# Group-norm attention, 1x1 convolution and gated-precision feed-forward over sixteen images

A Trainium2 kernel in raw Bass, and a series of changes to it. Each change is traced through the code, then its result is given.

The kernel keeps sixteen images in `x` and runs one program per engine, with every order between engines carried by semaphores. `run` walks image slots in two halves: each half is a unit of four heads, and the work on later images (group statistics, projections, splitting into high and low parts, stacking) is done between the scores of the current one. sp issues most DMAs: it copies the split parts into the ring buffers `q_stack` and `k_stack`, writes the negated row maxima into two extra rows of each 64-row half of `q_stack`, and moves heads and inverse denominators. TensorE computes a pass of scores for the maxima and a second pass for the probabilities, rotating over three PSUM banks for each. From the last attention slots on, `refine` runs the two RMS norms, the convolution and the feed-forward part image by image.

## The inputs

The reference program's inputs, by name, type and shape:

~~~text
x: float32 [16, 128, 32, 32]
L0_conv_norm_w: float32 [128]
L0_conv_norm_b: float32 [128]
L0_conv_qkv_w: float32 [384, 128]
L0_conv_qkv_b: float32 [384]
L0_conv_proj_w: float32 [128, 128]
L0_conv_proj_b: float32 [128]
L1_conv_norm1_w: float32 [1, 128, 1, 1]
L1_conv_conv_w: float32 [128, 128]
L1_conv_conv_b: float32 [128]
L1_conv_norm2_w: float32 [1, 128, 1, 1]
L1_conv_ffn_w1: float32 [512, 128]
L1_conv_ffn_b1: float32 [512]
L1_conv_ffn_w2: float32 [128, 512]
L1_conv_ffn_b2: float32 [128]
~~~

## The kernel

This version passes the check below. Parts that the changes do not touch are left out, as marked.

~~~python
import concourse.bass as bass
from concourse import mybir
from contextlib import ExitStack
IMAGES, C, PIXELS = 16, 128, 1024
HEADS, GROUPS, HIDDEN = 8, 32, 512
CH = C // HEADS
HALF = 512
NT = PIXELS // HALF
NK = PIXELS // 128
UNIT_HEADS = 4
UNITS = IMAGES * HEADS // UNIT_HEADS
STEPS = NT * NK
RING = 4
ROWS = 64
MAX_ROW = ROWS - 2
LEAD = 13
BANKS = 3
TILES = 4 * STEPS
GN_EPS, RMS_EPS = 1e-5, 1e-8
STACK_DMAS, ROW_DMAS, HEAD_DMAS, WEIGHT_DMAS = 18, 2, 8, 6
SCALE = 1.0 / CH ** 0.5
HB = HIDDEN // 128
CONV, FIRST = 2, 4
EARLY_X = 3
QUARTER = 256
QK_STEPS = (3, 6, 10, 13)
SIDE_STEPS = ((3, 4, 6, 9, 13, 15), QK_STEPS)
(NORM_W, NORM_B, Q_B, K_B, PROJ_B, RMS1_W, CONV_B, RMS2_W, FFN_B2, V_B, FFN_B1) = range(11)
PARAMS = FFN_B1 + HB
def at_least(eng, sem, value):
    if isinstance(value, int) and value <= 0:
        return
    eng.wait_ge(sem, value)
def settled(eng, sem, value):
    eng.wait_ge(sem, value)
def held(eng, value):
    if not is_number(value):
        eng.compute_val(value)
    return value
def is_number(v):
    return isinstance(v, int)
def score_head(k):
    return 2 * (k // 2) + 1 - k % 2
def images_until(b):
    return min(b + 1, IMAGES) if is_number(b) else b + 1
def is_first(b):
    return is_number(b) and b == 0
def has_image(b):
    return not is_number(b) or 0 <= b < IMAGES
def has_unit(u):
    return not is_number(u) or 0 <= u < UNITS
def one(b):
    return slice(b, b + 1) if is_number(b) else bass.ds(b, 1)
def early(c):
    return is_number(c) and c < 2 - FIRST
def norms(c):
    return has_image(c + CONV) or has_image(c + FIRST)
def build(nc, d):
    fp32, fp32r = mybir.dt.float32, mybir.dt.float32r
    ALU, ACT, AX = mybir.AluOpType, mybir.ActivationFunctionType, mybir.AxisListType
    with ExitStack() as ctx:
        def sb(name, shape, dt=fp32):
            return ctx.enter_context(nc.sbuf_tensor(name, shape, dt))
        def sem(name):
            return ctx.enter_context(nc.semaphore(name))
        x, params = sb("x_sb", [128, IMAGES, PIXELS]), sb("params_sb", [128, PARAMS])
        q_stack = sb("q_stack", [128, RING, NT, 2, HALF], fp32r)
        k_stack = sb("k_stack", [128, RING, 2, PIXELS], fp32r)
        probs = sb("probs", [128, 8, HALF])
# ... lines 70 to 93 left out
        wconv_high, wconv_low = sb("wconv_high", [128, C], fp32r), sb("wconv_low", [128, C], fp32r)
        w1_high, w1_low = q_high[:, 0:HIDDEN], q_low[:, 0:HIDDEN]
        square1, square2, normed2 = k_full[:, :], hid[:, :], q_full[:, :]
        normed1, act1 = k_high[:, :].bitcast(fp32), k_low[:, :].bitcast(fp32)
        act1_high, act1_low, normed2_high, normed2_low = (
            q_stack[:, place, i, :, :].rearrange("p a f -> p (a f)") for place in range(2) for i in range(2))
        old_values = values[:, 0, :, :, :].rearrange("p k h i -> p (k h i)")
        inv_rms1, sums = old_values[:, 0:PIXELS], old_values[:, PIXELS:PIXELS + HALF]
        inv_rms2, w12, result = raw[:, :], inv_den[:, :], attn[:, :]
        def act2(t, m):
            return probs[:, HB * t + m, :]
        averager = sb("averager", [128, 32])
        rms_in, rms_out, mean_eps, eps, neg_halves = (sb(name, [128, 16]) for name in (
            "rms_in", "rms_out", "mean_eps", "eps", "neg_halves"))
        psum = ctx.enter_context(nc.psum_tensor("psum", [128, 8, HALF], fp32))
        acc, misc = psum[:, 6, :], psum[:, 7, :]
        HIDDEN_BANKS, CONV_BANKS, SUMS_BANK, OUT_BANK = (0, 1, 2, 7), (3, 4), 5, 6
        def steps_of(part):
            return {None: range(STEPS), 0: range(2), 1: range(2, 7), 2: range(7, 13), 3: range(13, STEPS)}[part]
        def fills(b):
            return is_number(b) and b == -2
        def qk_bank(b, n):
            return psum[:, n, :] if fills(b) else misc
        weights_in, x_in = sem("weights_in"), [sem(f"x_in{n}") for n in range(EARLY_X)]
        x_rest_in = sem("x_rest_in")
        setup_done, stacks_set = sem("setup_done"), sem("stacks_set")
        stack_in, rows_in = sem("stack_in"), sem("rows_in")
        heads_in, inv_out, inv_in = sem("heads_in"), sem("inv_out"), sem("inv_in")
        stats_ready, gn_stats, gn_mean, gn_mix, gn_group, gn_var = (
            sem("stats_ready"), sem("gn_stats"), sem("gn_mean"), sem("gn_mix"), sem("gn_group"), sem("gn_var"))
        gn_scaled = sem("gn_scaled")
        hid_ready, qk_ready, qk_full, qk_high, split_done = (
            sem("hid_ready"), sem("qk_ready"), sem("qk_full"), sem("qk_high"), sem("split_done"))
        v_ready, v_full = sem("v_ready"), sem("v_full")
        max_ready, max_taken, neg_max_ready, high_ready, parts_ready, rows_ready = (
            sem("max_ready"), sem("max_taken"), sem("neg_max_ready"), sem("high_ready"), sem("parts_ready"),
            sem("rows_ready"))
        scores_ready, probs_ready, pv_done, acc_taken = (
            sem("scores_ready"), sem("probs_ready"), sem("pv_done"), sem("acc_taken"))
        inv_ready, attn_ready, proj_ready, proj_taken = (
            sem("inv_ready"), sem("attn_ready"), sem("proj_ready"), sem("proj_taken"))
        bias_ready, bias_taken = sem("bias_ready"), sem("bias_taken")
        mean_taken = sem("mean_taken")
        gn_step, added = sem("gn_step"), sem("added")
        ffn_weights_in, ffn_setup = sem("ffn_weights_in"), sem("ffn_setup")
        squares1, squares2, sums_ready, sums_taken = (
            sem("squares1"), sem("squares2"), sem("sums_ready"), sem("sums_taken"))
        rms_in_done, mean_ready, rms_ready, rms_stored, inv1_in, inv2_in = (
            sem("rms_in_done"), sem("mean_ready"), sem("rms_ready"), sem("rms_stored"), sem("inv1_in"), sem("inv2_in"))
        weights_rounded, weights_split = sem("weights_rounded"), sem("weights_split")
        normed1_ready, normed2_ready = sem("normed1_ready"), sem("normed2_ready")
        act1_rounded, act1_split, normed2_rounded, normed2_split = (
            sem("act1_rounded"), sem("act1_split"), sem("normed2_rounded"), sem("normed2_split"))
        conv_ready, conv_taken, hidden_ready, act2_ready, ffn_ready, result_ready, result_out = (
            sem("conv_ready"), sem("conv_taken"), sem("hidden_ready"), sem("act2_ready"), sem("ffn_ready"),
            sem("result_ready"), sem("result_out"))
        def run(eng, slot, refine, activate=lambda c: None):
            def image(b, parity):
                for half in range(2):
                    slot(b, parity, half)
            for b in range(-2, 2):
                image(b, b % 2)
            for i in range(1, IMAGES // 2 - 1):
                for parity in range(2):
                    image(i * 2 + parity, parity)
            image(IMAGES - 2, 0)
            slot(IMAGES - 1, 1, 0)
            for part in range(2):
                slot(IMAGES - 1, 1, 1, part)
            refine(-4)
            slot(IMAGES - 1, 1, 1, 2)
            refine(-3)
            slot(IMAGES - 1, 1, 1, 3)
            slot(IMAGES, 0, 0, 0)
            activate(-3)
            slot(IMAGES, 0, 0, 1)
            refine(-2)
            slot(IMAGES, 0, 0, 2)
            refine(-1)
            slot(IMAGES, 0, 0, 3)
            refine(0)
            for c in range(1, IMAGES - FIRST):
                refine(c)
            for c in range(IMAGES - FIRST, IMAGES):
                refine(c)
        def max_item(u, s):
            return divmod(u * STEPS + s + LEAD, STEPS)
        def max_tile(u, s, k):
            return 4 * (u * STEPS + s + LEAD) + k
        def image_of_x(b, lo=0, n=PIXELS):
            return x[:, one(b), lo:lo + n].squeeze(1)
        block = ctx.enter_context(nc.Block())
        @block.sync
        def _(sp):
            def load_x(b, signal):
                sp.dma_start(x[:, b, :], d["x"][b]).then_inc(signal, 16)
            def stack(c, half):
                at_least(sp, stack_in, (2 * c + half) * (16 * STACK_DMAS))
                for ready, count, pieces in (
                        (qk_high, 2 * c + 1, ((q_stack, 0, q_high), (q_stack, 1, q_high))),
                        (qk_high, 2 * c + 2, ((k_stack, 0, k_high), (k_stack, 2, k_high))),
                        (split_done, 2 * c + 2, ((q_stack, 2, q_low), (k_stack, 1, k_low)))):
                    sp.wait_ge(ready, count)
                    for dst, n, part in pieces:
                        for j in range(2):
                            lines = slice(64 * half + 32 * j, 64 * half + 32 * j + 32)
                            at = ROWS * j + CH * n
                            if dst is k_stack:
                                sp.dma_start(k_stack[at:at + CH, (2 * c + half) % RING, :, :].bitcast(fp32),
                                             part[lines, :].bitcast(fp32)).then_inc(stack_in, 16)
                                continue
                            for t in range(NT):
                                sp.dma_start(q_stack[at:at + CH, (2 * c + half) % RING, t, :, :].bitcast(fp32),
                                             part[lines, HALF * t:HALF * t + HALF].bitcast(fp32)).then_inc(stack_in, 16)
            def maximum_rows(v, t):
                sp.wait_ge(rows_ready, NT * v + t + 1)
                at_least(sp, rows_in, (NT * v + t) * (16 * ROW_DMAS))
                for j in range(2):
                    at = ROWS * j + MAX_ROW
                    row = q_stack[at:at + 2, v % RING, t, :, :].bitcast(fp32).rearrange("n p f -> n (p f)")
                    sp.dma_start(row.rearrange("n (k f) -> n k f", f=128),
                                 rows[16 * j:16 * j + 16, :].bitcast(fp32)).then_inc(rows_in, 16)
            def heads(half):
                for g in range(UNIT_HEADS):
                    h = UNIT_HEADS * half + g
                    rows = slice(CH * h, CH * h + CH)
                    sp.dma_start(attn[rows, :], raw[32 * g:32 * g + CH, :]).then_inc(heads_in, 16)
                    sp.dma_start(den[rows, :], raw[32 * g + CH:32 * g + CH + 1, :].rearrange(
                        "o (k f) -> o k f", k=CH)).then_inc(heads_in, 16)
            def slot(b, parity, half, part=None):
                u = b * 2 + half
                if has_unit(u - 1) and part in (None, 0):
                    at_least(sp, acc_taken, u * NT)
                    if half == 1:
                        at_least(sp, added, b * NT)
                        at_least(sp, inv_ready, b)
                    at_least(sp, heads_in, (u - 1) * (16 * HEAD_DMAS))
                    heads(1 - half)
                if has_unit(u) and part in (None, 1):
                    maximum_rows(u, 1)
                if half == 0 and has_image(b - 1) and part in (None, 1):
                    sp.wait_ge(inv_ready, b)
                    at_least(sp, proj_ready, (b - 1) * NT)
                    sp.dma_start(d["inv"].rearrange("h (k f) -> (h k) f", k=CH), inv[:, :]).then_inc(inv_out, 16)
                    sp.wait_ge(inv_out, b * 16)
                    for h in range(HEADS):
                        sp.dma_start(inv_den[CH * h:CH * h + CH, :],
                                     d["inv"][h:h + 1, :].broadcast_to([CH, PIXELS])).then_inc(inv_in, 16)
                if half == 0 and has_image(b + 1):
                    at_least(sp, scores_ready, u * TILES)
                    stack(b + 1, 1)
                if has_unit(u + 1):
                    maximum_rows(u + 1, 0)
                if half == 1 and has_image(b + 2):
                    at_least(sp, scores_ready, u * TILES)
                    stack(b + 2, 0)
                if half == 1 and EARLY_X <= b + 5 < IMAGES:
                    at_least(sp, x_rest_in, 16 * (b + 5 - EARLY_X))
                    load_x(b + 5, x_rest_in)
            def load_ffn_weights(c):
                if c == -FIRST:
                    sp.dma_start(wconv[:, :], d["wconv"]).then_inc(ffn_weights_in, 16)
                else:
                    sp.wait_ge(attn_ready, IMAGES)
                    sp.dma_start(w12, d["w12"]).then_inc(ffn_weights_in, 16)
            def refine(c):
                if is_number(c) and c in (-FIRST, -1):
                    load_ffn_weights(c)
                made, stored = held(sp, c + (FIRST + 1)), held(sp, c * 16 + 16 * (FIRST + 1))
                used2, used1 = held(sp, c + CONV), held(sp, c + FIRST)
                if norms(c):
                    sp.wait_ge(sums_taken, made)
                    for g in range(4):
                        sp.dma_start(rms_in[32 * g:32 * g + 32, :], sums[32 * g:32 * g + 1, :].rearrange(
                            "o (k f) -> o k f", k=32)).then_inc(rms_in_done, 16)
                    sp.wait_ge(rms_ready, made)
                    sp.dma_start(d["rms"].rearrange("a (k f) -> (a k) f", f=16), rms_out[:, :]).then_inc(rms_stored, 16)
                    sp.wait_ge(rms_stored, stored)
                    if has_image(c + FIRST):
                        at_least(sp, normed1_ready, used1)
                        sp.dma_start(inv_rms1, d["rms"][1:2, :].broadcast_to([128, PIXELS])).then_inc(inv1_in, 16)
                    if has_image(c + CONV):
                        at_least(sp, normed2_ready, used2)
                        sp.dma_start(inv_rms2, d["rms"][0:1, :].broadcast_to([128, PIXELS])).then_inc(inv2_in, 16)
            load_x(0, x_in[0])
            for tile, name in ((wq, "wq"), (wk, "wk"), (wv, "wv"), (wp, "wp"), (group_mean, "group_mean"),
                               (params, "params")):
                sp.dma_start(tile[:, :], d[name]).then_inc(weights_in, 16)
            for n in range(1, EARLY_X):
                load_x(n, x_in[n])
            sp.wait_ge(stacks_set, 2)
            run(sp, slot, refine)
        @block.gpsimd
        def _(pool):
            def maximum_parts(v, t):
                n = NT * v + t
                pool.wait_ge(neg_max_ready, n + 1)
                at_least(pool, rows_ready, n)
                nc.gpsimd.tensor_copy(parts[:, :, 0, :], neg_max[:, :, :]).then_inc(high_ready, 1)
                pool.wait_ge(high_ready, n + 1)
                nc.gpsimd.tensor_tensor(out=parts[:, :, 1, :], in0=neg_max[:, :, :], in1=parts[:, :, 0, :].bitcast(fp32),
                                        op=ALU.subtract).then_inc(parts_ready, 1)
            def group_statistics(b):
                step = (b + 2) * 5
                pool.wait_ge(mean_taken, b + 3)
                nc.gpsimd.tensor_tensor(out=g_dev, in0=mean_var[:, 0:1], in1=g_mean,
                                        op=ALU.subtract).then_inc(gn_step, 1)
                pool.wait_ge(gn_step, step + 1)
                nc.gpsimd.tensor_tensor(out=g_square, in0=g_dev, in1=g_dev, op=ALU.mult).then_inc(gn_step, 1)
                pool.wait_ge(gn_step, step + 2)
                nc.gpsimd.tensor_tensor(out=g_mix, in0=g_square, in1=mean_var[:, 1:2], op=ALU.add).then_inc(gn_mix, 1)
            def scale_and_shift(b):
                step = (b + 2) * 5
                pool.wait_ge(gn_var, b + 3)
                nc.gpsimd.tensor_tensor(out=g_rstd, in0=g_var, in1=neg_half, op=ALU.pow).then_inc(gn_step, 1)
                pool.wait_ge(gn_step, step + 3)
                at_least(pool, hid_ready, b + 2)
                nc.gpsimd.tensor_tensor(out=g_scale, in0=g_rstd, in1=params[:, NORM_W:NORM_W + 1],
                                        op=ALU.mult).then_inc(gn_step, 1)
                pool.wait_ge(gn_step, step + 4)
                nc.gpsimd.tensor_tensor(out=g_tmp, in0=g_mean, in1=g_scale, op=ALU.mult).then_inc(gn_step, 1)
                pool.wait_ge(gn_step, step + 5)
                nc.gpsimd.tensor_tensor(out=g_shift, in0=params[:, NORM_B:NORM_B + 1], in1=g_tmp,
                                        op=ALU.subtract).then_inc(gn_scaled, 1)
                pool.wait_ge(gn_scaled, b + 3)
                at_least(pool, v_ready, (b + 2) * 2)
                nc.gpsimd.tensor_scalar(hid[:, :], image_of_x(b + 2), g_scale, g_shift,
                                        op0=ALU.mult, op1=ALU.add).then_inc(hid_ready, 1)
            def split(full, high, low, c, n):
                pool.wait_ge(qk_full, 4 * c + 2 * n + 2)
                at_least(pool, stack_in, c * (2 * 16 * STACK_DMAS))
                nc.gpsimd.tensor_copy(high[:, :], full[:, :]).then_inc(qk_high, 1)
                pool.wait_ge(qk_high, 2 * c + n + 1)
                nc.gpsimd.tensor_tensor(out=low[:, :], in0=full[:, :], in1=high[:, :].bitcast(fp32),
                                        op=ALU.subtract).then_inc(split_done, 1)
            def slot(b, parity, half, part=None):
# ... lines 330 to 332 left out
                if half == 0:
# ... lines 334 to 338 left out
                    if has_image(b - 1) and part in (None, 2):
                        pool.wait_ge(inv_in, b * (16 * HEADS))
                        pool.wait_ge(heads_in, b * (2 * 16 * HEAD_DMAS))
                        nc.gpsimd.tensor_tensor(out=attn[:, :], in0=attn[:, :], in1=inv_den[:, :],
                                                op=ALU.mult).then_inc(attn_ready, 1)
                    if has_image(b - 1) and part in (None, 3):
                        for t in range(NT):
                            pool.wait_ge(proj_taken, (b - 1) * NT + (t + 1))
                            half_image = image_of_x(b - 1, HALF * t, HALF)
                            nc.gpsimd.tensor_tensor(out=half_image, in0=attn[:, HALF * t:HALF * t + HALF],
                                                    in1=half_image, op=ALU.add).then_inc(added, 1)
                if half == 1:
                    if has_image(b + 2):
                        split(q_full, q_high, q_low, b + 2, 0)
                    if has_unit(u + 1):
                        maximum_parts(u + 1, 0)
                    if has_image(b + 2):
                        split(k_full, k_high, k_low, b + 2, 1)
            def refine(c):
                if norms(c):
                    pool.wait_ge(rms_in_done, c * 64 + 64 * (FIRST + 1))
                    at_least(pool, rms_stored, c * 16 + 16 * FIRST)
                    nc.gpsimd.tensor_tensor(out=mean_eps[:, :], in0=rms_in[:, :], in1=eps[:, :],
                                            op=ALU.add).then_inc(mean_ready, 1)
                    pool.wait_ge(mean_ready, c + (FIRST + 1))
                    nc.gpsimd.tensor_tensor(out=rms_out[:, :], in0=mean_eps[:, :], in1=neg_halves[:, :],
                                            op=ALU.pow).then_inc(rms_ready, 1)
            nc.gpsimd.memset(q_stack[:, :, :, :, :].bitcast(fp32), 0.0).then_inc(stacks_set, 1)
            pool.wait_ge(weights_in, 16 * WEIGHT_DMAS)
            pool.wait_ge(setup_done, 3)
            nc.gpsimd.memset(neg_halves[:, :], -0.5).then_inc(ffn_setup, 1)
            nc.gpsimd.memset(eps[:, :], RMS_EPS).then_inc(ffn_setup, 1)
            run(pool, slot, refine)
        @block.tensor
        def _(pe):
            def values_of(c, part):
                if part == 0:
                    pe.wait_ge(hid_ready, c + 1)
                for k in range(4):
                    chunk = 4 * part + k
                    last = nc.tensor.matmul(misc[:, 128 * k:128 * k + 128], hid[:, 128 * chunk:128 * chunk + 128],
                                            wv[:, :], start=True, stop=True)
                last.then_inc(v_ready, 1)
            def side_jobs(b, parity, half, s):
                u = b * 2 + half
                c = b + 2
                if half == 0:
                    if s == 3 and (has_image(c) or has_image(b + 1)):
                        at_least(pe, qk_full, images_until(b + 1) * 4)
                    if s == 3 and has_image(c):
                        pe.wait_ge(gn_stats, b + 3)
# ... lines 390 to 425 left out
            def wait_for_bank(tile, freed):
                at_least(pe, freed, tile - BANKS + 1)
            def maximum_scores(u, s, k):
# ... lines 429 to 434 left out
                if step == 0 and k == 0:
                    pe.wait_ge(stack_in, unit * (16 * STACK_DMAS) + 16 * STACK_DMAS)
                wait_for_bank(tile, max_taken)
                nc.tensor.matmul(psum[:, BANKS + tile % BANKS, :],
                                 q_stack[used, place, chunk // 4, p, 128 * (chunk % 4):128 * (chunk % 4) + 128],
                                 k_stack[used, place, p, HALF * key_half:HALF * key_half + HALF],
                                 start=True, stop=True).then_inc(max_ready, 1)
            def scores(u, place, s, k):
                head, t, chunk, tile = score_head(k), s // NK, s % NK, u * TILES + 4 * s + k
                used = slice(ROWS * (head % 2), ROWS * (head % 2) + ROWS)
                p = head // 2
                if chunk == 0 and k == 0:
                    pe.wait_ge(rows_in, (NT * u + t + 1) * (16 * ROW_DMAS))
                wait_for_bank(tile, probs_ready)
                nc.tensor.matmul(psum[:, tile % BANKS, :], k_stack[used, place, p, 128 * chunk:128 * chunk + 128],
                                 q_stack[used, place, t, p, :],
                                 start=True, stop=True).then_inc(scores_ready, 1)
            def weigh_values(u, parity, half, s, lo, hi):
# ... lines 453 to 468 left out
            def weigh_before(u, parity, half, s, lo, hi):
                if s == 0:
                    if has_unit(u - 1):
                        if half == 0:
                            weigh_values(u - 1, 1 - parity, 1, STEPS - 1, lo, hi)
                        else:
                            weigh_values(u - 1, parity, 0, STEPS - 1, lo, hi)
                elif has_unit(u):
                    weigh_values(u, parity, half, s - 1, lo, hi)
# ... lines 478 to 491 left out
            def product(out, weights, high, low):
                w_high, w_low = weights
                nc.tensor.matmul(out, w_high, high, start=True, stop=False)
                nc.tensor.matmul(out, w_high, low, start=False, stop=False)
                return nc.tensor.matmul(out, w_low, high, start=False, stop=True)
            def convolve(c, t):
                if t == 0:
                    pe.wait_ge(act1_split, c + 1)
                at_least(pe, conv_taken, c * NT + (t - 1))
                half = slice(HALF * t, HALF * t + HALF)
                product(psum[:, CONV_BANKS[t], :], (wconv_high[:, :], wconv_low[:, :]),
                        act1_high[:, half], act1_low[:, half]).then_inc(conv_ready, 1)
            def hidden(c, t):
                half = slice(HALF * t, HALF * t + HALF)
                for m in range(HB):
                    if t == 0 and m == 0:
                        pe.wait_ge(normed2_split, c + 1)
                    at_least(pe, act2_ready, c * (NT * HB) + (t * HB + m - 3))
                    features = slice(128 * m, 128 * m + 128)
                    product(psum[:, HIDDEN_BANKS[m], :], (w1_high[:, features], w1_low[:, features]),
                            normed2_high[:, half], normed2_low[:, half]).then_inc(hidden_ready, 1)
            def down(c, t):
                at_least(pe, result_ready, c * NT + t)
                for m in range(HB):
                    pe.wait_ge(act2_ready, c * (NT * HB) + (t * HB + m + 1))
                    at = HIDDEN + 128 * m
                    mm = nc.tensor.matmul(psum[:, OUT_BANK, :], w12[:, at:at + 128], act2(t, m),
                                          start=(m == 0), stop=(m == HB - 1))
                mm.then_inc(ffn_ready, 1)
# ... lines 521 to 535 left out
            def refine(c):
# ... lines 537 to 541 left out
                if is_number(c) and c == 0:
                    pe.wait_ge(weights_split, 2)
                    pe.wait_ge(probs_ready, UNITS * TILES)
                    pe.wait_ge(acc_taken, UNITS * NT)
                    pe.wait_ge(proj_taken, IMAGES * NT)
                if has_image(c + CONV):
                    convolve(c + CONV, 0)
# ... lines 549 to 553 left out
                if has_image(c):
                    down(c, 0)
                    hidden(c, 1)
                    down(c, 1)
            pe.wait_ge(weights_in, 16 * WEIGHT_DMAS)
            pe.wait_ge(setup_done, 3)
            nc.tensor.matmul(misc[:, 0:1], wp[:, :], params[:, V_B:V_B + 1], start=True, stop=True).then_inc(bias_ready, 1)
# ... lines 561 to 563 left out
        def _(act):
            def clear_acc(u, s):
                if s % NK == 1 and has_unit(u if s > 1 else u - 1):
                    t = 0 if s > 1 else 1
                    v = u if s > 1 else u - 1
                    act.wait_ge(pv_done, v * STEPS + NK * (t + 1))
                    at_least(act, heads_in, v * (16 * HEAD_DMAS))
                    nc.scalar.copy(raw[:, HALF * t:HALF * t + HALF], acc).then_inc(acc_taken, 1)
            def side_jobs(b, parity, half, s, k):
# ... lines 573 to 612 left out
            def gelu_hidden(c, t):
                for m in range(HB):
                    act.wait_ge(hidden_ready, c * (NT * HB) + (t * HB + m + 1))
                    if m == 0:
                        at_least(act, ffn_ready, c * NT + (t - 1))
                    nc.scalar.activation(act2(t, m), psum[:, HIDDEN_BANKS[m], :], ACT.Gelu,
                                         bias=params[:, FFN_B1 + m:FFN_B1 + m + 1]).then_inc(act2_ready, 1)
            def store(c):
                act.wait_ge(result_ready, c * NT + NT)
                settled(act, ffn_weights_in, 16)
                act.dma_start(d["out"][one(c)].squeeze(0), result).then_inc(result_out, 16)
            def activate(c):
                act.wait_ge(normed1_ready, c + FIRST)
                at_least(act, conv_ready, (c + FIRST - 1) * NT)
                at_least(act, act1_split, c + (FIRST - 1))
                nc.scalar.activation(act1, normed1, ACT.Gelu)
                nc.scalar.activation(act1_high, normed1, ACT.Gelu).then_inc(act1_rounded, 1)
            def refine(c):
                if is_number(c) and -FIRST + 1 < c <= 0:
                    act.wait_ge(added, (c + FIRST + 1 if c < 0 else IMAGES) * NT)
                if has_image(c + FIRST) and not early(c):
                    at_least(act, sums_ready, c + FIRST)
# ... lines 635 to 641 left out
                if has_image(c):
                    gelu_hidden(c, 0)
                if has_image(c + FIRST - 1) and not is_first(c + FIRST - 1):
                    activate(c)
                if has_image(c):
                    gelu_hidden(c, 1)
                if has_image(c + CONV - 1):
                    act.wait_ge(normed2_ready, c + CONV)
                    at_least(act, hidden_ready, (c + CONV - 1) * (NT * HB))
                    nc.scalar.copy(normed2_high, normed2).then_inc(normed2_rounded, 1)
            act.wait_ge(weights_in, 16 * WEIGHT_DMAS)
            act.wait_ge(setup_done, 3)
            run(act, slot, refine, activate)
            store(IMAGES - 1)
            act.wait_ge(result_out, 16 * IMAGES)
        @block.vector
        def _(dve):
            def close_half(n):
                dve.wait_ge(max_taken, (n + 1) * (TILES // NT))
                at_least(dve, parts_ready, n)
                nc.vector.tensor_reduce(neg_max[:, :, :], maxes[:, n % NT, :, :, :], axis=AX.X, op=ALU.max,
                                        negate=True).then_inc(neg_max_ready, 1)
            def turn_half(n):
                dve.wait_ge(parts_ready, n + 1)
                at_least(dve, rows_in, n * (16 * ROW_DMAS))
                for q in range(4):
                    last = nc.vector.transpose(
                        rows[:, 32 * q:32 * q + 32].bitcast(fp32),
                        parts[32 * q:32 * q + 32, :, :, :].rearrange("q j n c -> q (j n c)").bitcast(fp32))
                last.then_inc(rows_ready, 1)
            def take_maxima(u, s):
                unit, step = max_item(u, s)
                half_unit = NT * unit + step // NK
                closes = step % NK == 0 and has_unit((half_unit - 1) // NT)
                if has_unit(unit):
                    for k in range(4):
                        j, key_half, p, chunk = k % 2, k // 2, step % 2, step // 2
                        dve.wait_ge(max_ready, max_tile(u, s, k) + 1)
                        if step % NK == 0 and k == 0:
                            at_least(dve, neg_max_ready, half_unit - 1)
                        nc.vector.tensor_reduce(maxes[:, chunk // 4, j, 4 * p + chunk % 4, key_half:key_half + 1],
                                                psum[:, BANKS + max_tile(u, s, k) % BANKS, :],
                                                axis=AX.X, op=ALU.max).then_inc(max_taken, 1)
                        if closes and k == 1:
                            close_half(half_unit - 1)
                elif closes:
                    close_half(half_unit - 1)
                if step % NK == 1 and has_unit((half_unit - 1) // NT):
                    turn_half(half_unit - 1)
            def statistics(c, t):
                if c < EARLY_X:
                    dve.wait_ge(x_in[c], 16)
                else:
                    dve.wait_ge(x_rest_in, 16 * (c - EARLY_X + 1))
                at_least(dve, gn_stats, c)
                nc.vector.bn_stats(stats[:, t, :], image_of_x(c, HALF * t, HALF)).then_inc(stats_ready, 1)
            def statistics_of_both(c):
                dve.wait_ge(stats_ready, 2 * c + 2)
                at_least(dve, gn_mix, c)
                nc.vector.memset(settle, 0.0)
                nc.vector.bn_aggr(mean_var[:, :], stats[:, :, :].rearrange("p a b -> p (a b)")).then_inc(gn_stats, 1)
            def side_jobs(b, parity, half, s):
                if half == 1 and has_image(b + 3):
                    if s in (3, 6):
                        statistics(b + 3, s // 6)
                    if s == 7:
                        statistics_of_both(b + 3)
                if half == 0 and fills(b) and s == 0:
                    statistics(0, 0)
                    statistics(0, 1)
                    statistics_of_both(0)
                    nc.vector.memset(k_stack[:, :, :, :].bitcast(fp32), 1.0).then_inc(stacks_set, 1)
                if half == 0 and s == 6 and has_image(b - 1):
                    dve.wait_ge(heads_in, b * (2 * 16 * HEAD_DMAS))
                    at_least(dve, inv_out, (b - 1) * 16)
                    nc.vector.reciprocal(inv[:, :], den[:, :]).then_inc(inv_ready, 1)
            def slot(b, parity, half, part=None):
                u = b * 2 + half
                for s in steps_of(part):
                    take_maxima(u, s)
                    side_jobs(b, parity, half, s)
            def split_weights(n, full, high, low):
                dve.wait_ge(ffn_weights_in, 16 * n)
                nc.vector.tensor_copy(high, full).then_inc(weights_rounded, 1)
                dve.wait_ge(weights_rounded, n)
                nc.vector.tensor_tensor(out=low, in0=full, in1=high.bitcast(fp32),
                                        op=ALU.subtract).then_inc(weights_split, 1)
            def convolved(c, t):
                dve.wait_ge(conv_ready, c * NT + (t + 1))
                half = image_of_x(c, HALF * t, HALF)
                nc.vector.scalar_tensor_tensor(out=half, in0=psum[:, CONV_BANKS[t], :], scalar=params[:, CONV_B:CONV_B + 1],
                                               in1=half, op0=ALU.add, op1=ALU.add).then_inc(conv_taken, 1)
            def activate(c):
                dve.wait_ge(act1_rounded, c + FIRST)
                nc.vector.tensor_tensor(out=act1_low, in0=act1, in1=act1_high.bitcast(fp32),
                                        op=ALU.subtract).then_inc(act1_split, 1)
            def refine(c):
                if early(c):
                    dve.wait_ge(added, (c + FIRST + 1) * NT)
                    dve.wait_ge(stack_in, UNITS * (16 * STACK_DMAS))
                    at_least(dve, sums_ready, c + FIRST)
                    whole = image_of_x(c + FIRST)
# ... lines 744 to 769 left out
                if has_image(c):
                    output_half(c, 0)
                if has_image(c + FIRST - 1) and not is_first(c + FIRST - 1):
                    activate(c)
                if is_number(c) and c == -1:
# ... lines 775 to 781 left out
            def output_half(c, t):
                dve.wait_ge(ffn_ready, c * NT + t + 1)
                if t == 0:
                    at_least(dve, result_out, c * 16)
                nc.vector.scalar_tensor_tensor(out=result[:, HALF * t:HALF * t + HALF], in0=psum[:, OUT_BANK, :],
                                               scalar=params[:, FFN_B2:FFN_B2 + 1], in1=image_of_x(c, HALF * t, HALF),
                                               op0=ALU.add, op1=ALU.add).then_inc(result_ready, 1)
            nc.vector.memset(neg_half, -0.5).then_inc(setup_done, 1)
            nc.vector.memset(gn_eps, GN_EPS).then_inc(setup_done, 1)
            nc.vector.memset(values[:, :, :, :, :], 1.0).then_inc(setup_done, 1)
            dve.wait_ge(weights_in, 16 * WEIGHT_DMAS)
            dve.wait_ge(setup_done, 3)
            dve.wait_ge(bias_ready, 1)
# ... lines 795 to 799 left out
def kernel(x, L0_conv_norm_w, L0_conv_norm_b, L0_conv_qkv_w, L0_conv_qkv_b, L0_conv_proj_w, L0_conv_proj_b,
# ... lines 801 to 805 left out
    def flat(a):
        return np.asarray(a).reshape(-1)
# ... lines 808 to 821 left out
    arrays = {
        "x": np.asarray(x).reshape(IMAGES, C, PIXELS),
        "params": np.stack(columns, axis=1),
        "wq": split_w[0], "wk": split_w[1], "wv": value_w,
# ... lines 826 to 834 left out
    d = {k: nc.dram_tensor(f"in_{k}", v.shape, fp32, kind="ExternalInput").ap() for k, v in arrays.items()}
    d["out"] = nc.dram_tensor("out", (IMAGES, C, PIXELS), fp32, kind="ExternalOutput").ap()
    d["inv"] = nc.dram_tensor("inv_den_rows", (HEADS, PIXELS), fp32, kind="Internal").ap()
    d["rms"] = nc.dram_tensor("inv_rms_rows", (2, PIXELS), fp32, kind="Internal").ap()
    build(nc, d)
    r = run_bass_kernel_spmd(nc, [{f"in_{k}": v for k, v in arrays.items()}], core_ids=[0])
    return r.results[0]["out"].reshape(IMAGES, C, 32, 32)
~~~

## The check

Each version is built for the chip and then run in the instruction-level simulator with its race detector on. The run must end, and the outputs must be finite and agree with the reference within bounds. A version can fail by a data race (a PSUM bank conflict among them), a semaphore race, a deadlock, NaN or inf, wrong values, a read of memory that it has not written, or a refusal by the build. The simulator fills memory that was never written with NaN and refuses most reads of bytes that still belong to an earlier tile.

## Change 1, to the kernel above

~~~diff
--- before.py
+++ after.py
@@ -21,7 +21,6 @@
 SCALE = 1.0 / CH ** 0.5
 HB = HIDDEN // 128
 CONV, FIRST = 2, 4
-EARLY_X = 3
 QUARTER = 256
 QK_STEPS = (3, 6, 10, 13)
 SIDE_STEPS = ((3, 4, 6, 9, 13, 15), QK_STEPS)
@@ -114,7 +113,7 @@
             return is_number(b) and b == -2
         def qk_bank(b, n):
             return psum[:, n, :] if fills(b) else misc
-        weights_in, x_in = sem("weights_in"), [sem(f"x_in{n}") for n in range(EARLY_X)]
+        weights_in, x_in = sem("weights_in"), [sem(f"x_in{n}") for n in range(4)]
         x_rest_in = sem("x_rest_in")
         setup_done, stacks_set = sem("setup_done"), sem("stacks_set")
         stack_in, rows_in = sem("stack_in"), sem("rows_in")
@@ -188,7 +187,6 @@
             def load_x(b, signal):
                 sp.dma_start(x[:, b, :], d["x"][b]).then_inc(signal, 16)
             def stack(c, half):
-                at_least(sp, stack_in, (2 * c + half) * (16 * STACK_DMAS))
                 for ready, count, pieces in (
                         (qk_high, 2 * c + 1, ((q_stack, 0, q_high), (q_stack, 1, q_high))),
                         (qk_high, 2 * c + 2, ((k_stack, 0, k_high), (k_stack, 2, k_high))),
@@ -207,7 +205,6 @@
                                              part[lines, HALF * t:HALF * t + HALF].bitcast(fp32)).then_inc(stack_in, 16)
             def maximum_rows(v, t):
                 sp.wait_ge(rows_ready, NT * v + t + 1)
-                at_least(sp, rows_in, (NT * v + t) * (16 * ROW_DMAS))
                 for j in range(2):
                     at = ROWS * j + MAX_ROW
                     row = q_stack[at:at + 2, v % RING, t, :, :].bitcast(fp32).rearrange("n p f -> n (p f)")
@@ -229,6 +226,9 @@
                         at_least(sp, inv_ready, b)
                     at_least(sp, heads_in, (u - 1) * (16 * HEAD_DMAS))
                     heads(1 - half)
+                if is_first(b) and half == 0:
+                    for n in range(4, IMAGES):
+                        load_x(n, x_rest_in)
                 if has_unit(u) and part in (None, 1):
                     maximum_rows(u, 1)
                 if half == 0 and has_image(b - 1) and part in (None, 1):
@@ -247,9 +247,6 @@
                 if half == 1 and has_image(b + 2):
                     at_least(sp, scores_ready, u * TILES)
                     stack(b + 2, 0)
-                if half == 1 and EARLY_X <= b + 5 < IMAGES:
-                    at_least(sp, x_rest_in, 16 * (b + 5 - EARLY_X))
-                    load_x(b + 5, x_rest_in)
             def load_ffn_weights(c):
                 if c == -FIRST:
                     sp.dma_start(wconv[:, :], d["wconv"]).then_inc(ffn_weights_in, 16)
@@ -279,7 +276,7 @@
             for tile, name in ((wq, "wq"), (wk, "wk"), (wv, "wv"), (wp, "wp"), (group_mean, "group_mean"),
                                (params, "params")):
                 sp.dma_start(tile[:, :], d[name]).then_inc(weights_in, 16)
-            for n in range(1, EARLY_X):
+            for n in range(1, 4):
                 load_x(n, x_in[n])
             sp.wait_ge(stacks_set, 2)
             run(sp, slot, refine)
@@ -689,10 +686,10 @@
                 if step % NK == 1 and has_unit((half_unit - 1) // NT):
                     turn_half(half_unit - 1)
             def statistics(c, t):
-                if c < EARLY_X:
+                if c < 4:
                     dve.wait_ge(x_in[c], 16)
                 else:
-                    dve.wait_ge(x_rest_in, 16 * (c - EARLY_X + 1))
+                    dve.wait_ge(x_rest_in, 16 * (IMAGES - 4))
                 at_least(dve, gn_stats, c)
                 nc.vector.bn_stats(stats[:, t, :], image_of_x(c, HALF * t, HALF)).then_inc(stats_ready, 1)
             def statistics_of_both(c):
~~~

The change loads four images of `x` at the start and the other twelve at image 0, and drops the `stack_in` wait in `stack` and the `rows_in` wait in `maximum_rows`. Two things are to be checked: whether each `rows_in` threshold is reached only by the row DMAs it stands for, and whether each `stack_in` threshold is reached only by the stack DMAs it stands for.

`maximum_rows` numbers its calls n = `NT * v + t` and issues 2 DMAs, 32 increments, per call. It waits for `rows_ready` at n + 1, which the last transpose of `turn_half(n)` gives after `at_least(dve, rows_in, n * (16 * ROW_DMAS))`. When call n issues, `rows_in` stands at 32n with nothing outstanding, so 32(n + 1) needs exactly its own two DMAs. This place holds.

`stack(0, 0)` runs in the second half slot of image -2 and `stack(0, 1)` in the next slot. Both wait for `qk_high` at 1 and 2 and `split_done` at 2, which the first call has already met, and the `scores_ready` value is negative and skipped. sp therefore issues 36 DMAs without waiting for any to land. TensorE waits for unit 0 at 16 * 18 = 288. By the Trainium skill's page "DMA: Bandwidth & Descriptors", a DMA's increments come from engines that finish independently. Increments of the second call can fill 288 while copies of the first are in flight, and TensorE then reads stack rows that have not arrived.

Verdict: it fails with a semaphore race.

Result: the version failed with a semaphore race.

~~~text
SemaphoreRace: PE (I-2721) waits for semaphore $108 stack_in >= 288, which can be met by SP (I-64) (incremented it to 16), SP (I-65) (incremented it to 32), SP (I-66) (incremented it to 48), SP (I-67) (incremented it to 64), SP (I-68) (incremented it to 80), SP (I-69) (incremented it to 96), SP (I-70) (incremented it to 112), SP (I-71) (incremented it to 128), SP (I-73) (incremented it to 144), SP (I-74) (incremented it to 160), SP (I-75) (incremented it to 176), SP (I-76) (incremented it to 192), SP (I-78) (incremented it to 208), SP (I-79) (incremented it to 224), SP (I-80) (incremented it to 240), SP (I-81) (incremented it to 256), SP (I-82) (incremented it to 272), SP (I-83) (incremented it to 288) and also by SP (I-68) (incremented it to 80), SP (I-69) (incremented it to 96), SP (I-70) (incremented it to 112), SP (I-71) (incremented it to 128), SP (I-73) (incremented it to 144), SP (I-74) (incremented it to 160), SP (I-75) (incremented it to 176), SP (I-76) (incremented it to 192), SP (I-78) (incremented it to 208), SP (I-79) (incremented it to 224), SP (I-80) (incremented it to 240), SP (I-81) (incremented it to 256), SP (I-82) (incremented it to 272), SP (I-83) (incremented it to 288), SP (I-85) (incremented it to 304), SP (I-86) (incremented it to 320), SP (I-87) (increme [cut]
~~~

## Change 2, to the kernel above

~~~diff
--- before.py
+++ after.py
@@ -17,11 +17,10 @@
 BANKS = 3
 TILES = 4 * STEPS
 GN_EPS, RMS_EPS = 1e-5, 1e-8
-STACK_DMAS, ROW_DMAS, HEAD_DMAS, WEIGHT_DMAS = 18, 2, 8, 6
+STACK_DMAS, ROW_DMAS, HEAD_DMAS, WEIGHT_DMAS = 12, 4, 8, 6
 SCALE = 1.0 / CH ** 0.5
 HB = HIDDEN // 128
 CONV, FIRST = 2, 4
-EARLY_X = 3
 QUARTER = 256
 QK_STEPS = (3, 6, 10, 13)
 SIDE_STEPS = ((3, 4, 6, 9, 13, 15), QK_STEPS)
@@ -114,7 +113,7 @@
             return is_number(b) and b == -2
         def qk_bank(b, n):
             return psum[:, n, :] if fills(b) else misc
-        weights_in, x_in = sem("weights_in"), [sem(f"x_in{n}") for n in range(EARLY_X)]
+        weights_in, x_in = sem("weights_in"), [sem(f"x_in{n}") for n in range(4)]
         x_rest_in = sem("x_rest_in")
         setup_done, stacks_set = sem("setup_done"), sem("stacks_set")
         stack_in, rows_in = sem("stack_in"), sem("rows_in")
@@ -229,6 +228,9 @@
                         at_least(sp, inv_ready, b)
                     at_least(sp, heads_in, (u - 1) * (16 * HEAD_DMAS))
                     heads(1 - half)
+                if is_first(b) and half == 0:
+                    for n in range(4, IMAGES):
+                        load_x(n, x_rest_in)
                 if has_unit(u) and part in (None, 1):
                     maximum_rows(u, 1)
                 if half == 0 and has_image(b - 1) and part in (None, 1):
@@ -247,9 +249,6 @@
                 if half == 1 and has_image(b + 2):
                     at_least(sp, scores_ready, u * TILES)
                     stack(b + 2, 0)
-                if half == 1 and EARLY_X <= b + 5 < IMAGES:
-                    at_least(sp, x_rest_in, 16 * (b + 5 - EARLY_X))
-                    load_x(b + 5, x_rest_in)
             def load_ffn_weights(c):
                 if c == -FIRST:
                     sp.dma_start(wconv[:, :], d["wconv"]).then_inc(ffn_weights_in, 16)
@@ -279,7 +278,7 @@
             for tile, name in ((wq, "wq"), (wk, "wk"), (wv, "wv"), (wp, "wp"), (group_mean, "group_mean"),
                                (params, "params")):
                 sp.dma_start(tile[:, :], d[name]).then_inc(weights_in, 16)
-            for n in range(1, EARLY_X):
+            for n in range(1, 4):
                 load_x(n, x_in[n])
             sp.wait_ge(stacks_set, 2)
             run(sp, slot, refine)
@@ -689,10 +688,10 @@
                 if step % NK == 1 and has_unit((half_unit - 1) // NT):
                     turn_half(half_unit - 1)
             def statistics(c, t):
-                if c < EARLY_X:
+                if c < 4:
                     dve.wait_ge(x_in[c], 16)
                 else:
-                    dve.wait_ge(x_rest_in, 16 * (c - EARLY_X + 1))
+                    dve.wait_ge(x_rest_in, 16 * (IMAGES - 4))
                 at_least(dve, gn_stats, c)
                 nc.vector.bn_stats(stats[:, t, :], image_of_x(c, HALF * t, HALF)).then_inc(stats_ready, 1)
             def statistics_of_both(c):
~~~

The change sets `STACK_DMAS` to 12 and `ROW_DMAS` to 4, loads four images of `x` at the start, and loads the other twelve together at image 0. Two things are to be checked: whether `stack` issues exactly `STACK_DMAS` DMAs on `stack_in` per call, and whether `maximum_rows` issues exactly `ROW_DMAS` DMAs on `rows_in` per call.

`stack` walks three groups. The first holds two `q_stack` pieces, each over two j and two t: 8 DMAs. The second holds two `k_stack` pieces over two j: 4. The third holds one piece of each: 4 + 2. A call issues 18 DMAs, 288 increments, while TensorE now waits for unit 0 at 16 * 12 = 192. The first twelve can make 192, or counts from the third group can stand in for some of them, so the wait settles on no fixed set. Copies of `q_low`, `k_low` or even the high parts can be in flight when the matmul reads the stacks.

`maximum_rows` issues one DMA per j, 32 increments per call, against `ROW_DMAS` = 4. Call 1 waits for `rows_ready` at 2 from `turn_half(1)`, which waits for `rows_in` at 64, and only call 0's 32 exist: a closed circle. It is met second, because those rows derive from maximum tiles that TensorE computes only after its `stack_in` wait. The semaphore race on `stack_in` comes first.

Verdict: it fails with a semaphore race.

Result: the version failed with a semaphore race.

~~~text
SemaphoreRace: PE (I-2815) waits for semaphore $108 stack_in >= 192, which can be met by SP (I-64) (incremented it to 16), SP (I-65) (incremented it to 32), SP (I-66) (incremented it to 48), SP (I-67) (incremented it to 64), SP (I-68) (incremented it to 80), SP (I-69) (incremented it to 96), SP (I-70) (incremented it to 112), SP (I-71) (incremented it to 128), SP (I-73) (incremented it to 144), SP (I-74) (incremented it to 160), SP (I-75) (incremented it to 176), SP (I-76) (incremented it to 192) and also by SP (I-68) (incremented it to 80), SP (I-69) (incremented it to 96), SP (I-70) (incremented it to 112), SP (I-71) (incremented it to 128), SP (I-73) (incremented it to 144), SP (I-74) (incremented it to 160), SP (I-75) (incremented it to 176), SP (I-76) (incremented it to 192), SP (I-78) (incremented it to 208), SP (I-79) (incremented it to 224), SP (I-80) (incremented it to 240), SP (I-81) (incremented it to 256): on hardware the wait may pass after either.
~~~

## Change 3, to the kernel above

~~~diff
--- before.py
+++ after.py
@@ -114,7 +114,7 @@
             return is_number(b) and b == -2
         def qk_bank(b, n):
             return psum[:, n, :] if fills(b) else misc
-        weights_in, x_in = sem("weights_in"), [sem(f"x_in{n}") for n in range(EARLY_X)]
+        weights_in, x_in = sem("weights_in"), [sem(f"x_in{n}") for n in range(4)]
         x_rest_in = sem("x_rest_in")
         setup_done, stacks_set = sem("setup_done"), sem("stacks_set")
         stack_in, rows_in = sem("stack_in"), sem("rows_in")
@@ -229,6 +229,9 @@
                         at_least(sp, inv_ready, b)
                     at_least(sp, heads_in, (u - 1) * (16 * HEAD_DMAS))
                     heads(1 - half)
+                if is_first(b) and half == 0:
+                    for n in range(4, IMAGES):
+                        load_x(n, x_rest_in)
                 if has_unit(u) and part in (None, 1):
                     maximum_rows(u, 1)
                 if half == 0 and has_image(b - 1) and part in (None, 1):
@@ -247,9 +250,6 @@
                 if half == 1 and has_image(b + 2):
                     at_least(sp, scores_ready, u * TILES)
                     stack(b + 2, 0)
-                if half == 1 and EARLY_X <= b + 5 < IMAGES:
-                    at_least(sp, x_rest_in, 16 * (b + 5 - EARLY_X))
-                    load_x(b + 5, x_rest_in)
             def load_ffn_weights(c):
                 if c == -FIRST:
                     sp.dma_start(wconv[:, :], d["wconv"]).then_inc(ffn_weights_in, 16)
@@ -279,7 +279,7 @@
             for tile, name in ((wq, "wq"), (wk, "wk"), (wv, "wv"), (wp, "wp"), (group_mean, "group_mean"),
                                (params, "params")):
                 sp.dma_start(tile[:, :], d[name]).then_inc(weights_in, 16)
-            for n in range(1, EARLY_X):
+            for n in range(1, 4):
                 load_x(n, x_in[n])
             sp.wait_ge(stacks_set, 2)
             run(sp, slot, refine)
@@ -689,10 +689,10 @@
                 if step % NK == 1 and has_unit((half_unit - 1) // NT):
                     turn_half(half_unit - 1)
             def statistics(c, t):
-                if c < EARLY_X:
+                if c < 4:
                     dve.wait_ge(x_in[c], 16)
                 else:
-                    dve.wait_ge(x_rest_in, 16 * (c - EARLY_X + 1))
+                    dve.wait_ge(x_rest_in, 16 * (IMAGES - 4))
                 at_least(dve, gn_stats, c)
                 nc.vector.bn_stats(stats[:, t, :], image_of_x(c, HALF * t, HALF)).then_inc(stats_ready, 1)
             def statistics_of_both(c):
~~~

The change loads four images of `x` on their own semaphores at the start and the other twelve together at image 0, with one full-count wait in `statistics`. Two things are to be checked: whether the `x_rest_in` threshold equals the total of all increments made on it, and whether every image of `x` is loaded exactly once, before any engine reads it.

The bulk loop runs under `is_first(b) and half == 0`, once, for n = 4 to 15: twelve DMAs of 16 increments each. The diff deletes the per-slot load, which was the other source of `x_rest_in`, so the total is 192. For c of 4 and above, `statistics` waits at `16 * (IMAGES - 4)` = 192. Any unfinished load leaves the count below that, so partial counts cannot replace one another, and passing the wait means all twelve have landed.

Images 0 to 3 are issued before `run`, one DMA on each of the four semaphores in `x_in`, and `statistics` waits for 16 on the matching one. With images 4 to 15 from the loop, each image is written by one load only. Both waits stand before `bn_stats`, and the waits of later readers are untouched. `statistics(4, 0)` is called in image 1's second half slot, whereas sp reaches the loop at image 0 after waits that belong to images 0 and 1. No circle arises, and no load meets a reader of its image.

Verdict: it passes the check.

Result: the version passed the check.

## Change 4, on top of change 3

~~~diff
--- before.py
+++ after.py
@@ -21,7 +21,6 @@
 SCALE = 1.0 / CH ** 0.5
 HB = HIDDEN // 128
 CONV, FIRST = 2, 4
-EARLY_X = 3
 QUARTER = 256
 QK_STEPS = (3, 6, 10, 13)
 SIDE_STEPS = ((3, 4, 6, 9, 13, 15), QK_STEPS)
@@ -207,7 +206,6 @@
                                              part[lines, HALF * t:HALF * t + HALF].bitcast(fp32)).then_inc(stack_in, 16)
             def maximum_rows(v, t):
                 sp.wait_ge(rows_ready, NT * v + t + 1)
-                at_least(sp, rows_in, (NT * v + t) * (16 * ROW_DMAS))
                 for j in range(2):
                     at = ROWS * j + MAX_ROW
                     row = q_stack[at:at + 2, v % RING, t, :, :].bitcast(fp32).rearrange("n p f -> n (p f)")
~~~

The change deletes the constant `EARLY_X` and removes the wait on `rows_in` at the head of `maximum_rows`. Two things are to be checked: whether no remaining line that is evaluated reads `EARLY_X`, and whether the `rows_in` increments of one `maximum_rows` call have all landed before the next call issues its DMAs.

In the version it starts from, `x_in` is built with `range(4)`, the early loop is `range(1, 4)`, and `statistics` compares with 4 and waits at `16 * (IMAGES - 4)`. The per-slot load that tested `EARLY_X` is gone, and `early` uses `FIRST`. The only printed line that holds the name is its definition, so deleting it leaves no printed reader without a value.

Call n = `NT * v + t` of `maximum_rows` issues two DMAs, 32 increments on `rows_in`, after `sp.wait_ge(rows_ready, NT * v + t + 1)`. The only increment of `rows_ready` is on the last transpose of `turn_half`, one per call. Before its transposes, `turn_half(n)` executes `at_least(dve, rows_in, n * (16 * ROW_DMAS))`, which is 32n, the full total of calls 0 to n - 1. So `rows_ready` at n + 1 implies that every earlier row DMA has landed; for n = 0 there is none. The deleted line asked for the same 32n. TensorE's threshold 32(n + 1) in `scores` still needs both DMAs of call n, since no later call is issued before they have landed.

Verdict: it passes the check.

Result: the version passed the check.
